# A change to a kernel

A Trainium2 kernel in raw Bass. Each change is traced through the code before it is run; then its result is given, and at the end why.

## The inputs

From the reference program:

~~~python
kernel_name = 'mk_adj_resnorm_d2_adj_r2_476b26'
~~~

The reference program's inputs, by name, type and shape:

~~~text
x: float32 [16, 512, 256]
adj: float32 [16, 512, 512]
L0_gnn_Wv: float32 [256, 256]
L0_gnn_bv: float32 [256]
L0_gnn_aw: float32 [512, 1]
L0_gnn_ab: float32 [1]
L0_gnn_Wk: float32 [3, 256, 256]
L0_gnn_bk: float32 [3, 256]
L1_gnn_W1: float32 [512, 256]
L1_gnn_b1: float32 [512]
L1_gnn_gamma: float32 [512]
L1_gnn_beta: float32 [512]
L1_gnn_W2: float32 [256, 512]
L1_gnn_b2: float32 [256]
~~~

## The kernel

This version passes the check below. Parts that the changes do not touch are left out, as marked.

~~~python
from contextlib import ExitStack
import concourse.bass as bass
from concourse import mybir
P = 128
F32 = mybir.dt.float32
F32R = mybir.dt.float32r
ALU = mybir.AluOpType
ACT = mybir.ActivationFunctionType
AX_X = mybir.AxisListType.X
DMA = 16
class Count:
    def __init__(self, sem, per, unit=1):
        self.sem, self.per, self.unit = sem, per, unit
    def value(self, n, k):
        return (n * self.per + k) * self.unit
class Graph:
    def __init__(self, n, parity):
        self.n, self.parity = n, parity
def wait(engine, count, n, k):
    value = count.value(n, k)
    if isinstance(value, int) and value <= 0:
        return
    engine.wait_ge(count.sem, value)
def gnn_resnorm(nc, x, adj, Wv, bv, aw, ab, Wk, bk, W1, b1, gamma, beta, W2, b2, out):
    G, N, D = x.shape
    HID = W1.shape[0]
    NB, DB, HB = N // P, D // P, HID // P
    EPS = 1e-5
    NEG = 0.2
    DA = D + 2
    LN_STEPS = 2 * NB + 2
    assert N == 512 and HID == 512 and D == 256 and G % 2 == 0
    with ExitStack() as ctx:
        def sb(name, shape, dt=F32):
            return ctx.enter_context(nc.sbuf_tensor(name, shape, dt))
        def sem(name):
            return ctx.enter_context(nc.semaphore(name))
        def per_graph(name, per, unit=1):
            return Count(sem(name), per, unit)
        ident = sb("ident", [P, P])
        wa_hi, wa_lo = (sb(f"wa_{s}", [P, DB, DA], F32R) for s in ("hi", "lo"))
# ... lines 42 to 44 left out
        score_const = sb("score_const", [P, 2])
# ... lines 46 to 50 left out
        small = sb("small", [P, 16])
# ... lines 52 to 91 left out
        pb = [ctx.enter_context(nc.psum_tensor(f"pb{i}", [P, 512], F32)) for i in range(4)]
        pc = [ctx.enter_context(nc.psum_tensor(f"pc{i}", [P, 512], F32)) for i in range(4)]
        bank_xt = [pb[0], pb[1]]
        bank_a = [pb[2], pb[3], pb[0], pb[1]]
        bank_si = pb[2]
        bank_adj = [pb[0], pb[1], pb[3], pb[2]]
        bank_l0 = pb
        M_ORDER = (2, 3, 0, 1)
        bank_l1 = [pc[2], pc[3], pc[0], pc[1]]
        ident_done = sem("ident_done")
        score_in, wk_in, w1_in, w2_in, rows_in = (
            sem(s) for s in ("score_in", "wk_in", "w1_in", "w2_in", "rows_in"))
        set_dve = sem("set_dve")
        set_act = sem("set_act")
        set_pe = sem("set_pe")
        set_pool = sem("set_pool")
        x_loaded, adj_loaded, w_loaded = (
            per_graph(s, 1, DMA) for s in ("x_loaded", "adj_loaded", "w_loaded"))
        stored = per_graph("stored", 2, DMA)
        xt_ps, proj_a, si_ps, adj_t, proj_b, hop1, hop2 = (
            per_graph(s, k) for s, k in (("xt_ps", DB), ("proj_a", NB), ("si_ps", 1), ("adj_t", NB),
                                         ("proj_b", NB), ("hop1", NB), ("hop2", NB)))
        xt_hi_done, xt_lo_done = per_graph("xt_hi_done", DB), per_graph("xt_lo_done", DB)
        y2_hi_done, y2_lo_done = per_graph("y2_hi_done", NB), per_graph("y2_lo_done", NB)
        scores_done, score_cols, si_rep_done = (
            per_graph("scores_done", NB), per_graph("score_cols", 2), per_graph("si_rep_done", 1))
# ... lines 118 to 148 left out
        wa_f = alpha[:, 0:2, :].rearrange("p a n -> p (a n)")[:, 0:DB * DA].rearrange(
            "p (k c) -> p k c", c=DA)
        wb_f = alpha[:, 2:4, :]
# ... lines 152 to 157 left out
        ab_f = h[:, 2, D:D + 1]
# ... lines 159 to 163 left out
        def f32(ap):
            return ap.bitcast(F32)
        block = ctx.enter_context(nc.Block())
        def all_graphs(engine, steps):
            def run(*graphs):
                for step, g, *rest in steps(*graphs):
                    if g is not None:
                        step(g, *rest)
            def around(n, parity):
                return [Graph(n + k, (parity + k) % 2) for k in (-1, 0, 1, 2)]
            run(None, None, None, Graph(0, 0))
            run(None, None, Graph(0, 0), Graph(1, 1))
            run(None, *around(0, 0)[1:])
            with engine.Fori(0, (G - 4) // 2) as i:
                run(*around(i * 2 + 1, 1))
                run(*around(i * 2 + 2, 0))
            run(*around(G - 3, 1))
            run(*around(G - 2, 0)[:3], None)
            run(*around(G - 1, 1)[:2], None, None)
            run(Graph(G - 1, 1), None, None, None)
        def once(g):
            return g if g is not None and isinstance(g.n, int) and g.n == 0 else None
        def last(g):
            return g if g is not None and isinstance(g.n, int) and g.n == G - 1 else None
        def before_last(g):
            return None if last(g) else g
        @block.sync
        def _(sp):
            def across(row):
                return row.partition_broadcast(P)
            def load_x(n, parity):
                sp.dma_start(x_in[parity][:, :, :],
                             x[bass.ds(n, 1), :, :].rearrange("g (r p) c -> p (g r) c", p=P)
                             ).then_inc(x_loaded.sem, DMA)
            load_x(0, 0)
            sp.dma_start(wv_f, Wv.rearrange("(k p) c -> p k c", p=P)).then_inc(score_in, DMA)
            sp.dma_start(aw_f, across(aw.rearrange("a b -> (a b)"))).then_inc(score_in, DMA)
            sp.dma_start(bv_f, across(bv)).then_inc(score_in, DMA)
            sp.dma_start(ab_f, across(ab)).then_inc(score_in, DMA)
            def load_adj(n):
                sp.dma_start(adj_in[:, :, :],
                             adj[bass.ds(n, 1), :, :].rearrange("g (r p) c -> p (g r) c", p=P)
                             ).then_inc(adj_loaded.sem, DMA)
                sp.dma_start(w_row[:, :], adj[bass.ds(n, 1), 0:1, :].rearrange("g a c -> (g a c)")
                             .partition_broadcast(P)).then_inc(w_loaded.sem, DMA)
            sp.dma_start(wa_f[:, :, 0:D], Wk[2].rearrange("(k p) c -> p k c", p=P)).then_inc(wk_in, DMA)
            sp.dma_start(wb_f[:, :, 0:D], Wk[1].rearrange("(k p) c -> p k c", p=P)).then_inc(wk_in, DMA)
            sp.dma_start(wb_f[:, :, D:2 * D], Wk[0].rearrange("(k p) c -> p k c", p=P)).then_inc(wk_in, DMA)
            load_adj(0)
            sp.dma_start(w1_f, W1.rearrange("(k p) c -> p k c", p=P)).then_inc(w1_in, DMA)
            sp.dma_start(w2_f, W2.rearrange("(k p) c -> p k c", p=P)).then_inc(w2_in, DMA)
            sp.dma_start(gamma_f, across(gamma)).then_inc(w2_in, DMA)
            sp.dma_start(beta_f, across(beta)).then_inc(w2_in, DMA)
            sp.dma_start(bk_f, across(bk.rearrange("a c -> (a c)")).rearrange("p (a c) -> p a c", c=D)
                         ).then_inc(rows_in, DMA)
            sp.dma_start(b1_row[:, :], across(b1)).then_inc(rows_in, DMA)
            sp.dma_start(b2_row[:, :], across(b2)).then_inc(rows_in, DMA)
            def adj_of(g):
                wait(sp, inc_done, g.n - 1, 1)
                wait(sp, dn_sum, g.n - 1, NB)
                load_adj(g.n)
            def x_after(g):
                wait(sp, x_loaded, g.n, 1)
                wait(sp, res_done, g.n - 1, NB)
                load_x(g.n + 1, 1 - g.parity)
            def store(n):
                for s in range(2):
                    wait(sp, out_done, n, 2 * s + 2)
                    sp.dma_start(out[bass.ds(n, 1), s * N // 2:(s + 1) * N // 2, :]
                                 .rearrange("g (r p) c -> p (g r) c", p=P),
                                 y[:, 2 * s:2 * s + 2, :]).then_inc(stored.sem, DMA)
            sp.wait_ge(set_dve, SET_BW)
            x_after(Graph(0, 0))
            adj_of(Graph(1, 1))
# ... lines 238 to 248 left out
            for n in range(G - 3, G):
                store(n)
            wait(sp, stored, G - 1, 2)
        @block.tensor
        def _(pe):
            def product(bank, blocks, signal, ready=None, start=True, stop=True):
                for k, terms in enumerate(blocks):
                    if ready:
                        ready(k)
                    for t, (left, right) in enumerate(terms):
                        last = nc.tensor.matmul(
                            bank[:, 0:right.shape[-1]], left, right, start=(start and k == 0 and t == 0),
                            stop=(stop and k == len(blocks) - 1 and t == len(terms) - 1))
                if stop:
                    last.then_inc(signal, 1)
            def transposes(bank, blocks, signal):
                for t, block_in in enumerate(blocks):
                    last = nc.tensor.transpose(bank[:, t * P:(t + 1) * P], block_in, ident[:, :])
                last.then_inc(signal, 1)
            def cols(ap, k, b):
                return ap[:, k, b * P:(b + 1) * P]
            def transpose_x(g):
                xs = x_in[g.parity]
                wait(pe, x_loaded, g.n, 1)
                for k in range(DB):
                    wait(pe, hop2_read, g.n - 1, 1 + k)
                    transposes(bank_xt[k], [cols(xs, r, k) for r in range(NB)], xt_ps.sem)
            def project_a(g):
                wait(pe, xt_hi_done, g.n, DB)
                wait(pe, xt_lo_done, g.n, DB)
                if once(g):
                    pe.wait_ge(set_dve, SET_WA)
                for r in range(NB):
                    if r < 2:
# ... lines 283 to 286 left out
            def transpose_si(g):
                wait(pe, si_rep_done, g.n, 1)
                wait(pe, y2_lo_done, g.n, 1)
                transposes(bank_si, [si_rep[:, r, :] for r in range(NB)], si_ps.sem)
# ... lines 291 to 299 left out
            def project_b(g):
                if once(g):
                    pe.wait_ge(set_dve, SET_WB)
                for r in range(NB):
                    wait(pe, alpha_done, g.n, bank_adj.index(bank_l0[r]) + 1)
                    product(bank_l0[r], [[(cols(a, k, r), b[:, k, :])
                                          for a, b in ((xt_hi, wb_hi), (xt_hi, wb_lo), (xt_lo, wb_hi))]
                                         for k in range(DB)], proj_b.sem)
            def hop_one(g):
                def split(j):
                    wait(pe, al_hi_done, g.n, j + 1)
                    wait(pe, al_lo_done, g.n, j + 1)
# ... lines 312 to 316 left out
            def hop_two(g):
                def split(j):
                    wait(pe, v_hi_done, g.n, j + 1)
                    wait(pe, v_lo_done, g.n, j + 1)
                for r in range(NB):
                    product(bank_l0[r], [[(cols(a, j, r), b[:, j, :])
                                          for a, b in ((al_hi, v_hi), (al_hi, v_lo), (al_lo, v_hi))]
                                         for j in range(NB)], hop2.sem, split if r == 0 else None)
            def edges_of_x(g):
                def split(c):
                    wait(pe, x1_hi_done, g.n, c + 1)
                    wait(pe, x1_lo_done, g.n, c + 1)
                if once(g):
                    pe.wait_ge(set_dve, SET_END)
                    pe.wait_ge(set_act, SET_ACT_END)
                wait(pe, inc_done, g.n, 1)
                for t, e in enumerate(M_ORDER):
# ... lines 334 to 336 left out
            def nodes_of_m(g):
                def split(t):
                    wait(pe, m_hi_done, g.n, max(t, M_ORDER.index(0)) + 1)
                    wait(pe, m_lo_done, g.n, max(t, M_ORDER.index(0)) + 1)
                wait(pe, inc_t_done, g.n, NB)
                for d in range(DB):
                    product(pc[d], [[(cols(a, e, d), inc_t[g.parity][:, e, :]) for a in (m_hi, m_lo)]
                                    for e in M_ORDER], ut_ps.sem, split if d == 0 else None)
            def hidden(g):
                def terms(c, d):
                    return [(cols(a, d, c), b[:, d, :])
                            for a, b in ((ut_hi, w1t_hi), (ut_hi, w1t_lo), (ut_lo, w1t_hi))]
# ... lines 349 to 358 left out
            def transpose_h(g):
                wait(pe, h_done, g.n, NB)
                for k in range(HB):
                    wait(pe, z_done, g.n, k + 1)
                    transposes(bank_l1[k], [cols(h, c, k) for c in range(NB)], ht_ps.sem)
            def hidden_out(g):
                def split(k):
                    wait(pe, ht_hi_done, g.n, k + 1)
                    wait(pe, ht_lo_done, g.n, k + 1)
                for c in range(NB):
                    product(bank_l1[c], [[(cols(a, k, c), b[:, k, :])
                                          for a, b in ((ht_hi, w2c_hi), (ht_hi, w2c_lo), (ht_lo, w2c_hi))]
                                         for k in range(HB)], hw_ps.sem, split if c == 0 else None)
            def edges_of_hw(g):
                def split(c):
                    wait(pe, hw_hi_done, g.n, c + 1)
                    wait(pe, hw_lo_done, g.n, c + 1)
                for e in range(NB):
                    product(bank_l1[e], [[(cols(inc, c, e), b[:, c, :]) for b in (hw_hi, hw_lo)]
                                         for c in range(NB)], m2_ps.sem, split if e == 0 else None)
            def nodes_of_m2(g):
                def split(e):
                    wait(pe, m2_hi_done, g.n, e + 1)
                    wait(pe, m2_lo_done, g.n, e + 1)
                for c in range(NB):
                    product(bank_l1[c], [[(cols(inc_t[g.parity], e, c), b[:, e, :]) for b in (m_hi, m_lo)]
                                         for e in range(NB)], y_ps.sem, split if c == 0 else None)
            def second_weights(g):
                pe.wait_ge(w1_in, DMA)
                for d in range(DB):
                    transposes(pc[d], [cols(w1_f, k, d) for k in range(HB)], set_pe)
                pe.wait_ge(set_dve, SET_BW)
                for b in range(2):
                    transposes(pc[2 + b], [w2_g[:, o, k * P:(k + 1) * P] for k in (2 * b, 2 * b + 1)
                                           for o in range(DB)], set_pe)
            def beta_row(g):
                pe.wait_ge(set_dve, SET_BW + 1)
                transposes(pc[0], [bw_rep[:, o, :] for o in range(DB)], set_pe)
            pe.wait_ge(ident_done, 2)
            def steps(done, second, first, after):
                return ((edges_of_x, second), (transpose_si, first), (transpose_adj, first, 0, 1),
                        (nodes_of_m, second), (transpose_adj, first, 2, 3),
                        (hidden, second), (project_b, first), (transpose_h, second), (hop_one, first),
                        (second_weights, once(first)), (hidden_out, second), (hop_two, first),
                        (beta_row, once(first)), (transpose_x, after),
                        (edges_of_hw, second), (project_a, after), (nodes_of_m2, second))
            all_graphs(pe, steps)
        @block.scalar
        def _(act):
            def copy(dst, src, signal, scale=1.0):
                nc.scalar.activation(dst, src, ACT.Copy, scale=scale).then_inc(signal, 1)
            def x_hi(g):
                for k in range(DB):
                    wait(act, xt_ps, g.n, k + 1)
                    copy(xt_hi[:, k, :], bank_xt[k][:, :], xt_hi_done.sem)
            def proj_a_hi(g):
                for r in range(NB):
                    wait(act, proj_a, g.n, r + 1)
                    copy(y2_hi[:, r, 0:D], bank_a[r][:, 0:D], y2_hi_done.sem)
            def score_rows(g):
                wait(act, si_ps, g.n, 1)
                wait(act, lrelu_done, g.n - 1, NB)
                copy(si_row[:, :], bank_si[:, :], si_rows.sem)
                copy(si_row2[:, :], bank_si[:, :], si_rows.sem, scale=NEG)
            def exps(g, *blocks):
                for j in blocks:
                    wait(act, lrelu_done, g.n, j + 1)
                    nc.scalar.activation(alpha[:, j, :], alpha[:, j, :], ACT.Exp,
                                         bias=score2[:, j:j + 1]).then_inc(exp_done.sem, 1)
            def incidence_t(g, *blocks):
                for j in blocks:
                    wait(act, adj_t, g.n, j + 1)
                    wait(act, inc_t_done, g.n, j - 1)
                    nc.scalar.activation(sign[:, j % 2, :], bank_adj[j][:, :], ACT.Sign
                                         ).then_inc(sign_done.sem, 1)
                    wait(act, sign_done, g.n, j + 1)
                    if j == 0:
                        wait(act, be_done, g.n - 1, 1)
                    nc.scalar.activation(inc_t[g.parity][:, j, :], sign[:, j % 2, :], ACT.Square,
                                         accum_out=be_count[:, j:j + 1]).then_inc(inc_t_done.sem, 1)
            def alpha_hi(g):
                for j in range(NB):
                    wait(act, alpha_done, g.n, j + 1)
                    copy(al_hi[:, j, :], alpha[:, j, :], al_hi_done.sem)
            def proj_b_out(g):
                for r in range(NB):
                    wait(act, proj_b, g.n, r + 1)
                    if r == 0:
                        wait(act, x1_done, g.n - 1, NB)
                    copy(y10[:, r, :], bank_l0[r][:, :], y10_done.sem)
            def v_part_hi(g):
                for r in range(NB):
                    wait(act, v_done, g.n, r + 1)
                    copy(v_hi[:, r, :], y10[:, r, 0:D], v_hi_done.sem)
            def x1_part_hi(g):
                wait(act, m_ps, g.n - 1, NB)
                for r in range(NB):
                    wait(act, x1_done, g.n, r + 1)
                    copy(x1_hi[:, r, :], x1[:, r, :], x1_hi_done.sem)
            def m_part_hi(g):
                for t, e in enumerate(M_ORDER):
                    wait(act, m_ps, g.n, t + 1)
                    wait(act, be_done, g.n, 2)
                    copy(m_hi[:, e, :], pc[e][:, 0:D], m_hi_done.sem, scale=be[g.parity][:, e:e + 1])
            def ut_part_hi(g, d):
                wait(act, ut_ps, g.n, d + 1)
                copy(ut_hi[:, d, :], pc[d][:, :], ut_hi_done.sem)
            def result(g):
                wait(act, shift2_done, g.n, 1)
                for c in range(NB):
                    nc.scalar.activation(y[:, c, :], y[:, c, :], ACT.Identity, bias=shift2[:, c:c + 1],
                                         scale=rstd2[:, c:c + 1]).then_inc(out_done.sem, 1)
            def relu_h(g):
                for c in range(NB):
                    wait(act, z_done, g.n, c + 1)
                    nc.scalar.activation(h[:, c, :], h[:, c, :], ACT.Relu).then_inc(h_done.sem, 1)
            def ht_part_hi(g):
                for k in range(HB):
                    wait(act, ht_ps, g.n, k + 1)
                    copy(ht_hi[:, k, :], bank_l1[k][:, :], ht_hi_done.sem)
            def hw_part_hi(g):
                for c in range(NB):
                    wait(act, hw_done, g.n, c + 1)
                    copy(hw_hi[:, c, :], hw[:, c, :], hw_hi_done.sem)
            def m2_part_hi(g):
                for e in range(NB):
                    wait(act, m2_ps, g.n, e + 1)
                    copy(m_hi[:, e, :], bank_l1[e][:, 0:D], m2_hi_done.sem, scale=be[g.parity][:, e:e + 1])
            def first_weights(g):
                act.wait_ge(wk_in, 3 * DMA)
                copy(wb_hi[:, :, :], wb_f, set_act)
                act.wait_ge(set_dve, SET_SCORE)
                copy(wa_hi[:, :, :], wa_f, set_act)
            def second_weights(g):
                for d in range(DB):
                    act.wait_ge(set_pe, d + 1)
                    copy(w1t_hi[:, d, :], pc[d][:, :], set_act)
                for b in range(2):
                    act.wait_ge(set_pe, DB + b + 1)
                    copy(w2c_hi[:, 2 * b:2 * b + 2, :], pc[2 + b][:, :].rearrange("p (k c) -> p k c", c=D),
                         set_act)
            def beta_row(g):
                act.wait_ge(set_pe, DB + 3)
                copy(bw_row[:, :], pc[0][:, 0:D], set_act)
            def steps(done, second, first, after):
                return ((m_part_hi, second), (score_rows, first), (incidence_t, first, 0),
                        (ut_part_hi, second, 0), (exps, first, 0), (ut_part_hi, second, 1),
                        (incidence_t, first, 1), (exps, first, 1, 2, 3), (incidence_t, first, 2, 3),
                        (alpha_hi, first), (relu_h, second), (proj_b_out, first),
                        (ht_part_hi, second), (result, done), (v_part_hi, first),
                        (second_weights, once(first)), (hw_part_hi, second), (beta_row, once(first)),
                        (x_hi, after), (first_weights, once(after)), (m2_part_hi, second),
                        (x1_part_hi, first), (proj_a_hi, after))
            all_graphs(act, steps)
        @block.vector
        def _(dve):
            def lo_of(dst, src, hi, signal):
                nc.vector.tensor_tensor(dst, src, f32(hi), ALU.subtract).then_inc(signal, 1)
            def x_lo(g, k):
                wait(dve, xt_hi_done, g.n, k + 1)
                lo_of(xt_lo[:, k, :], bank_xt[k][:, :], xt_hi[:, k, :], xt_lo_done.sem)
            def proj_a_lo(g):
                for r in range(NB):
                    wait(dve, y2_hi_done, g.n, r + 1)
                    nc.vector.tensor_tensor(scores[:, r, :], bank_a[r][:, D:DA], score_const[:, :],
                                            ALU.add).then_inc(scores_done.sem, 1)
                    lo_of(y2_lo[:, r, :], bank_a[r][:, 0:D], y2_hi[:, r, 0:D], y2_lo_done.sem)
                wait(dve, scores_done, g.n, NB)
# ... lines 527 to 530 left out
                nc.vector.tensor_scalar(score2[:, :], scores[:, :, 0], NEG, None, ALU.mult
                                        ).then_inc(score_cols.sem, 1)
            def lrelu(g, *blocks):
                wait(dve, si_rows, g.n, 2)
                wait(dve, score_cols, g.n, 2)
                for j in blocks:
                    if j == 0:
                        wait(dve, dn_sum, g.n - 1, NB)
                    nc.vector.scalar_tensor_tensor(alpha[:, j, :], si_row[:, :], score8[:, j:j + 1],
                                                   si_row2[:, :], ALU.add, ALU.max).then_inc(lrelu_done.sem, 1)
            def alphas(g):
                for j in range(NB):
                    wait(dve, exp_done, g.n, j + 1)
                    wait(dve, sign_done, g.n, j + 1)
                    nc.vector.tensor_tensor(alpha[:, j, :], bank_adj[j][:, :], alpha[:, j, :],
                                            ALU.mult).then_inc(alpha_done.sem, 1)
            def first_hop(g):
                for r in range(NB):
                    wait(dve, hop1, g.n, r + 1)
                    nc.vector.tensor_scalar(rowsum[:, r:r + 1], bank_l0[r][:, D:D + 1], 1e-12, None,
                                            ALU.add).then_inc(rowinv_done.sem, 1)
                    wait(dve, rowinv_done, g.n, 2 * r + 1)
                    nc.vector.reciprocal(rowinv[:, r:r + 1], rowsum[:, r:r + 1]).then_inc(rowinv_done.sem, 1)
                    wait(dve, rowinv_done, g.n, 2 * r + 2)
                    nc.vector.scalar_tensor_tensor(y10[:, r, 0:D], bank_l0[r][:, 0:D], rowinv[:, r:r + 1],
                                                   y10[:, r, 0:D], ALU.mult, ALU.add).then_inc(v_done.sem, 1)
            def second_hop(g, *rows):
                wait(dve, bias_done, g.n, 1)
                for r in rows:
# ... lines 560 to 568 left out
            def moments(g, src, made, stats, mean_var, var, ln, r):
# ... lines 570 to 575 left out
                if r == NB - 1:
                    wait(dve, ln, g.n, 2 * NB - 1)
                    nc.vector.tensor_scalar(var[:, 0:r], mean_var[:, 0:r, 1], EPS, None,
                                            ALU.add).then_inc(ln.sem, 1)
                    nc.vector.bn_aggr(mean_var[:, r, :], stats[:, r, :]).then_inc(ln.sem, 1)
                    wait(dve, ln, g.n, 2 * NB + 1)
                    nc.vector.tensor_scalar(var[:, r:r + 1], mean_var[:, r, 1:2], EPS, None,
                                            ALU.add).then_inc(ln.sem, 1)
            def normalise(g, dst, src, mean_var, rstd, done):
                for r in range(NB):
                    nc.vector.tensor_scalar(dst(r), src(r), mean_var[:, r, 0:1], rstd[:, r:r + 1],
                                            ALU.subtract, ALU.mult).then_inc(done.sem, 1)
            def x1_out(g):
                wait(dve, rstd0_done, g.n, 1)
                wait(dve, x1_b2_done, g.n - 1, 2)
                normalise(g, lambda r: x1[:, r, :], lambda r: y10[:, r, D:2 * D], moments0, rstd0, x1_done)
            def incidence(g):
                wait(dve, m2_ps, g.n - 1, NB)
                wait(dve, adj_loaded, g.n, 1)
                nc.vector.tensor_scalar(inc[:, :, :], adj_in[:, :, :], 0.0, None,
                                        ALU.not_equal).then_inc(inc_done.sem, 1)
            def degree_sums(g, r):
                wait(dve, adj_loaded, g.n, 1)
                wait(dve, w_loaded, g.n, 1)
                wait(dve, al_lo_done, g.n, NB)
                nc.vector.scalar_tensor_tensor(alpha[:, r, :], adj_in[:, r, :], 0.0, w_row[:, :],
                                               ALU.not_equal, ALU.mult,
                                               accum_out=deg[:, 0, r:r + 1]).then_inc(dn_sum.sem, 1)
            def degree_inverses(g):
                total, no_edge, safe, inverse = (deg[:, i, :] for i in range(4))
                wait(dve, dn_sum, g.n, NB)
# ... lines 607 to 617 left out
            def edge_inverses(g):
                wait(dve, inc_t_done, g.n, NB)
                nc.vector.tensor_scalar(be_max[:, :], be_count[:, :], 1.0, None, ALU.max
                                        ).then_inc(be_done.sem, 1)
                wait(dve, be_done, g.n, 1)
                nc.vector.reciprocal(be[g.parity][:, :], be_max[:, :]).then_inc(be_done.sem, 1)
            def m_part_lo(g):
                for t, e in enumerate(M_ORDER):
                    wait(dve, m_hi_done, g.n, t + 1)
                    nc.vector.scalar_tensor_tensor(m_lo[:, e, :], pc[e][:, 0:D], be[g.parity][:, e:e + 1],
                                                   f32(m_hi[:, e, :]), ALU.mult, ALU.subtract
                                                   ).then_inc(m_lo_done.sem, 1)
            def ut_part_lo(g, d):
                wait(dve, ut_hi_done, g.n, d + 1)
                lo_of(ut_lo[:, d, :], pc[d][:, :], ut_hi[:, d, :], ut_lo_done.sem)
            def z_out(g):
                wait(dve, dn_step, g.n, 5)
                for c in range(NB):
                    wait(dve, z_ps, g.n, c + 1)
                    nc.vector.scalar_tensor_tensor(h[:, c, :], bank_l1[c][:, :], dn[g.parity][:, c:c + 1],
                                                   b1_row[:, :], ALU.mult, ALU.add).then_inc(z_done.sem, 1)
            def h_moments(g, *blocks):
                for c in blocks:
                    moments(g, h[:, c, :], h_done, stats1, moments1, var1, ln1, c)
            def ht_part_lo(g):
                for k in range(HB):
                    wait(dve, ht_hi_done, g.n, k + 1)
                    lo_of(ht_lo[:, k, :], bank_l1[k][:, :], ht_hi[:, k, :], ht_lo_done.sem)
            def hw_out(g, c):
                wait(dve, rstd1_done, g.n, 1)
                if once(g):
                    dve.wait_ge(set_act, SET_ACT_END)
                wait(dve, hw_ps, g.n, c + 1)
                nc.vector.scalar_tensor_tensor(hw[:, c, :], bank_l1[c][:, 0:D], rstd1[:, c:c + 1],
                                               bw_row[:, :], ALU.mult, ALU.add).then_inc(hw_done.sem, 1)
            def m2_part_lo(g):
                for e in range(NB):
                    wait(dve, m2_hi_done, g.n, e + 1)
                    nc.vector.scalar_tensor_tensor(m_lo[:, e, :], bank_l1[e][:, 0:D], be[g.parity][:, e:e + 1],
                                                   f32(m_hi[:, e, :]), ALU.mult, ALU.subtract
                                                   ).then_inc(m2_lo_done.sem, 1)
            def y_out(g, c):
                if c == 0:
                    wait(dve, x1_b2_done, g.n, 2)
                    wait(dve, stored, g.n - 1, 2)
                wait(dve, y_ps, g.n, c + 1)
                nc.vector.scalar_tensor_tensor(y[:, c, :], bank_l1[c][:, 0:D], dn[g.parity][:, c:c + 1],
                                               x1_b2[:, c, :], ALU.mult, ALU.add
                                               ).then_inc(y_done.sem, 1)
            def y_moments(g, *blocks):
                for c in blocks:
                    moments(g, y[:, c, :], y_done, stats2, moments2, var2, ln2, c)
            def result_shift(g):
                wait(dve, rstd2_done, g.n, 1)
                wait(dve, out_done, g.n - 1, NB)
                nc.vector.scalar_tensor_tensor(shift2[:, :], moments2[:, :, 0], -1.0, rstd2[:, :],
                                               ALU.mult, ALU.mult).then_inc(shift2_done.sem, 1)
            steps_done = [0]
            def then(instruction, wait_for_it=False):
                steps_done[0] += 1
                instruction.then_inc(set_dve, 1)
                if wait_for_it:
                    dve.wait_ge(set_dve, steps_done[0])
            def dot(dst, a, b):
                then(nc.vector.scalar_tensor_tensor(left_over[:, 0:a.shape[-1]], a, 1.0, b, ALU.mult, ALU.mult,
                                                    accum_out=dst), True)
            then(nc.vector.memset(f32(y2_hi[:, :, D:D + 1]), 1.0))
            then(nc.vector.memset(f32(y2_hi[:, :, D + 1:DA]), 0.0))
            then(nc.vector.memset(minus_half[:, :], -0.5))
            def first_weights(g):
                dve.wait_ge(score_in, 4 * DMA)
                for s in range(2):
                    for k in range(DB):
                        dot(wa_f[:, k, D + s:D + s + 1], wv_f[:, k, :], aw_f[:, s * D:(s + 1) * D])
                    dot(small[:, s:s + 1], bv_f, aw_f[:, s * D:(s + 1) * D])
                then(nc.vector.tensor_copy(score_const[:, 0:1], small[:, 0:1]))
                then(nc.vector.tensor_tensor(score_const[:, 1:2], small[:, 1:2], ab_f, ALU.add))
                assert steps_done[0] == SET_SCORE
                dve.wait_ge(set_act, 2)
                then(nc.vector.tensor_tensor(wa_lo[:, :, :], wa_f, f32(wa_hi[:, :, :]), ALU.subtract))
                then(nc.vector.tensor_tensor(wb_lo[:, :, :], wb_f, f32(wb_hi[:, :, :]), ALU.subtract))
                assert steps_done[0] == SET_WB
            def second_weights(g):
                dve.wait_ge(rows_in, 3 * DMA)
                then(nc.vector.tensor_tensor(bk_row[:, :], bk_f[:, 0, :], bk_f[:, 1, :], ALU.add), True)
                then(nc.vector.tensor_tensor(bk_row[:, :], bk_row[:, :], bk_f[:, 2, :], ALU.add), True)
                assert steps_done[0] == SET_BIAS
                dve.wait_ge(w2_in, 3 * DMA)
                for o in range(DB):
                    then(nc.vector.scalar_tensor_tensor(w2_g[:, o, :], w2_f[:, o, :], 1.0, gamma_f, ALU.mult,
                                                        ALU.mult, accum_out=small[:, 4 + o:5 + o]), True)
                    then(nc.vector.tensor_scalar(small[:, 6 + o:7 + o], small[:, 4 + o:5 + o], 1.0 / HID,
                                                 None, ALU.mult), True)
                    then(nc.vector.tensor_scalar(w2_g[:, o, :], w2_g[:, o, :], small[:, 6 + o:7 + o], None,
                                                 ALU.subtract), True)
                for o in range(DB):
                    dot(small[:, 2 + o:3 + o], w2_f[:, o, :], beta_f)
                then(nc.vector.tensor_copy(bw_rep, small[:, 2:4].rearrange("p (a b) -> p a b", b=1)
                                           .to_broadcast([P, DB, P])))
                assert steps_done[0] == SET_BW
            def second_weights_lo(g):
                for d in range(DB):
                    dve.wait_ge(set_act, 3 + d)
                    then(nc.vector.tensor_tensor(w1t_lo[:, d, :], pc[d][:, :], f32(w1t_hi[:, d, :]),
                                                 ALU.subtract))
                for b in range(2):
                    dve.wait_ge(set_act, 5 + b)
                    then(nc.vector.tensor_tensor(w2c_lo[:, 2 * b:2 * b + 2, :],
                                                 pc[2 + b][:, :].rearrange("p (k c) -> p k c", c=D),
                                                 f32(w2c_hi[:, 2 * b:2 * b + 2, :]), ALU.subtract))
                assert steps_done[0] == SET_END
            def steps(done, second, first, after):
                return ((m_part_lo, second), (lrelu, first, 0, 1, 2),
                        (ut_part_lo, second, 0), (lrelu, first, 3), (ut_part_lo, second, 1), (y_moments, before_last(done), 0, 1, 2, 3),
                        (alphas, first), (edge_inverses, first), (second_weights, once(first)),
                        (z_out, second), (h_moments, second, 0, 1), (result_shift, done),
                        (ht_part_lo, second), (h_moments, second, 2, 3), (first_hop, first),
                        (second_weights_lo, once(first)), (hw_out, second, 0), (degree_sums, first, 0), (hw_out, second, 1),
                        (degree_sums, first, 1), (hw_out, second, 2), (degree_sums, first, 2),
                        (hw_out, second, 3), (degree_sums, first, 3), (degree_inverses, first),
                        (second_hop, first, 0, 1, 2), (x_lo, after, 0), (x_lo, after, 1),
                        (first_weights, once(after)),
                        (second_hop, first, 3), (m2_part_lo, second), (incidence, first),
                        (x1_out, first), (y_out, second, 0),
                        (y_moments, last(second), 0), (y_out, second, 1), (y_moments, last(second), 1),
                        (proj_a_lo, after), (y_out, second, 2), (y_moments, last(second), 2),
                        (y_out, second, 3), (y_moments, last(second), 3))
            all_graphs(dve, steps)
        @block.gpsimd
        def _(pool):
            def alpha_lo(g):
                for j in range(NB):
                    wait(pool, al_hi_done, g.n, j + 1)
                    if j == 0:
                        wait(pool, hop2, g.n - 1, NB)
                    nc.gpsimd.tensor_tensor(al_lo[:, j, :], alpha[:, j, :], f32(al_hi[:, j, :]),
                                            ALU.subtract).then_inc(al_lo_done.sem, 1)
            def v_part_lo(g):
                for r in range(NB):
                    wait(pool, v_hi_done, g.n, r + 1)
                    nc.gpsimd.tensor_tensor(v_lo[:, r, :], y10[:, r, 0:D], f32(v_hi[:, r, :]),
                                            ALU.subtract).then_inc(v_lo_done.sem, 1)
            def hw_part_lo(g):
                for c in range(NB):
                    wait(pool, hw_hi_done, g.n, c + 1)
                    nc.gpsimd.tensor_tensor(hw_lo[:, c, :], hw[:, c, :], f32(hw_hi[:, c, :]), ALU.subtract
                                            ).then_inc(hw_lo_done.sem, 1)
            def add_bias(g):
                wait(pool, y10_done, g.n, NB)
                if once(g):
                    pool.wait_ge(set_dve, SET_BIAS)
                nc.gpsimd.tensor_tensor(y10[:, :, D:2 * D], y10[:, :, D:2 * D],
                                        bk_row[:, :].rearrange("p (a c) -> p a c", a=1)
                                        .to_broadcast([P, NB, D]), ALU.add).then_inc(bias_done.sem, 1)
            def inverse_root(g, dst, var, ln, done):
                wait(pool, ln, g.n, LN_STEPS)
                nc.gpsimd.tensor_tensor(dst[:, :], var[:, :], minus_half[:, :], ALU.pow).then_inc(done.sem, 1)
            def root0(g):
                inverse_root(g, rstd0, var0, ln0, rstd0_done)
            def root1(g):
                inverse_root(g, rstd1, var1, ln1, rstd1_done)
            def root2(g):
                inverse_root(g, rstd2, var2, ln2, rstd2_done)
            def x1_part_lo(g):
                for r in range(NB):
                    wait(pool, x1_hi_done, g.n, r + 1)
                    nc.gpsimd.tensor_tensor(x1_lo[:, r, :], x1[:, r, :], f32(x1_hi[:, r, :]),
                                            ALU.subtract).then_inc(x1_lo_done.sem, 1)
            def double_x1(g):
                wait(pool, y_done, g.n - 1, NB)
                wait(pool, x1_done, g.n, NB)
                nc.gpsimd.tensor_tensor(x1_b2[:, :, :], x1[:, :, :], b2_row[:, :].rearrange(
                    "p (a c) -> p a c", a=1).to_broadcast([P, NB, D]), ALU.add).then_inc(x1_b2_done.sem, 1)
                wait(pool, x1_b2_done, g.n, 1)
                nc.gpsimd.tensor_tensor(x1_b2[:, :, :], x1_b2[:, :, :], x1[:, :, :], ALU.add
                                        ).then_inc(x1_b2_done.sem, 1)
            nc.gpsimd.memset(ident[:, :], 0.0).then_inc(ident_done, 1)
            pool.wait_ge(ident_done, 1)
            nc.gpsimd.affine_select(out=ident[:, :], in_=ident[:, :], compare_op=ALU.not_equal, fill=1.0,
                                    base=0, pattern=[[-1, P]], channel_multiplier=1).then_inc(ident_done, 1)
            def steps(done, second, first, after):
                return ((root2, done), (alpha_lo, first), (add_bias, first), (root1, second),
                        (v_part_lo, first), (hw_part_lo, second), (root0, first),
                        (x1_part_lo, first), (double_x1, first))
            all_graphs(pool, steps)
SET_SCORE = 3 + 6 + 2
SET_WA = SET_SCORE + 1
SET_WB = SET_WA + 1
SET_BIAS = SET_WB + 2
SET_BW = SET_BIAS + 6 + 2 + 1
SET_END = SET_BW + 4
SET_ACT_END = 7
_INS = ["x", "adj", "L0_gnn_Wv", "L0_gnn_bv", "L0_gnn_aw", "L0_gnn_ab", "L0_gnn_Wk", "L0_gnn_bk",
        "L1_gnn_W1", "L1_gnn_b1", "L1_gnn_gamma", "L1_gnn_beta", "L1_gnn_W2", "L1_gnn_b2"]
_OUT = ((16, 512, 256), "float32")
def kernel(**inputs):
    import numpy as _np
    import concourse.bacc as _bacc
    from concourse import mybir as _mybir
    from concourse.bass_utils import run_bass_kernel_spmd as _run
    nc = _bacc.Bacc("TRN2", target_bir_lowering=False, num_devices=1)
    arrays, args = {}, []
    for name in _INS:
        a = _np.ascontiguousarray(inputs[name])
        arrays[f"in_{name}"] = a
        args.append(nc.dram_tensor(f"in_{name}", a.shape, _mybir.dt.from_np(a.dtype), kind="ExternalInput").ap())
    shape, dtype = _OUT
    args.append(nc.dram_tensor("out_0", shape, _mybir.dt.from_np(_np.dtype(dtype)), kind="ExternalOutput").ap())
# ... lines 826 to 828 left out
~~~

## The check

Each version is built for the chip and then run in the instruction-level simulator with its race detector on. The run must end, and the outputs must be finite and agree with the reference within bounds. A version can fail by a data race, a semaphore race, a deadlock, NaN or inf, wrong values, a read of memory that it has not written, or a refusal by the build. The simulator fills memory that was never written with NaN and refuses most reads of bytes that still belong to an earlier tile. The race detector takes semaphore waits and drains, with what follows from them, as order. Queue order serves between TensorE's matmuls and transposes, except in the row-tile case below; on another engine it does not order a compute instruction's write after an earlier compute instruction's read, whatever the distance. It also counts as data races, when nothing orders them, two engines on one PSUM bank and 32-partition quadrant, reads included; two matmuls from different row tiles of one tiling mode into one bank and quadrant; and two Pool instructions in which different Q7 cores both read or both write the same 16 partitions, the cores being counted from each operand's start partition. A wait on an engine's compute instruction covers its earlier compute instructions. Most reads of SBUF or PSUM bytes last written under another tensor's name are refused, padding included.

## Change 1, to the kernel above

~~~diff
--- before.py
+++ after.py
@@ -99,8 +99,8 @@
         M_ORDER = (2, 3, 0, 1)
         bank_l1 = [pc[2], pc[3], pc[0], pc[1]]
         ident_done = sem("ident_done")
-        score_in, wk_in, w1_in, w2_in, rows_in = (
-            sem(s) for s in ("score_in", "wk_in", "w1_in", "w2_in", "rows_in"))
+        score_in, wa_in, wb_in, w1_in, w2_in, rows_in = (
+            sem(s) for s in ("score_in", "wa_in", "wb_in", "w1_in", "w2_in", "rows_in"))
         set_dve = sem("set_dve")
         set_act = sem("set_act")
         set_pe = sem("set_pe")
@@ -206,9 +206,9 @@
                              ).then_inc(adj_loaded.sem, DMA)
                 sp.dma_start(w_row[:, :], adj[bass.ds(n, 1), 0:1, :].rearrange("g a c -> (g a c)")
                              .partition_broadcast(P)).then_inc(w_loaded.sem, DMA)
-            sp.dma_start(wa_f[:, :, 0:D], Wk[2].rearrange("(k p) c -> p k c", p=P)).then_inc(wk_in, DMA)
-            sp.dma_start(wb_f[:, :, 0:D], Wk[1].rearrange("(k p) c -> p k c", p=P)).then_inc(wk_in, DMA)
-            sp.dma_start(wb_f[:, :, D:2 * D], Wk[0].rearrange("(k p) c -> p k c", p=P)).then_inc(wk_in, DMA)
+            sp.dma_start(wa_f[:, :, 0:D], Wk[2].rearrange("(k p) c -> p k c", p=P)).then_inc(wa_in, DMA)
+            sp.dma_start(wb_f[:, :, 0:D], Wk[1].rearrange("(k p) c -> p k c", p=P)).then_inc(wb_in, DMA)
+            sp.dma_start(wb_f[:, :, D:2 * D], Wk[0].rearrange("(k p) c -> p k c", p=P)).then_inc(wb_in, DMA)
             load_adj(0)
             sp.dma_start(w1_f, W1.rearrange("(k p) c -> p k c", p=P)).then_inc(w1_in, DMA)
             sp.dma_start(w2_f, W2.rearrange("(k p) c -> p k c", p=P)).then_inc(w2_in, DMA)
@@ -383,10 +383,11 @@
                 for c in range(NB):
                     product(bank_l1[c], [[(cols(inc_t[g.parity], e, c), b[:, e, :]) for b in (m_hi, m_lo)]
                                          for e in range(NB)], y_ps.sem, split if c == 0 else None)
-            def second_weights(g):
+            def transpose_w1(g):
                 pe.wait_ge(w1_in, DMA)
                 for d in range(DB):
                     transposes(pc[d], [cols(w1_f, k, d) for k in range(HB)], set_pe)
+            def transpose_w2(g):
                 pe.wait_ge(set_dve, SET_BW)
                 for b in range(2):
                     transposes(pc[2 + b], [w2_g[:, o, k * P:(k + 1) * P] for k in (2 * b, 2 * b + 1)
@@ -394,13 +395,23 @@
             def beta_row(g):
                 pe.wait_ge(set_dve, SET_BW + 1)
                 transposes(pc[0], [bw_rep[:, o, :] for o in range(DB)], set_pe)
+            def keep_warm(g, products):
+                for _ in range(products):
+                    nc.tensor.transpose(pc[3][:, 0:P], ident[:, :], ident[:, :])
             pe.wait_ge(ident_done, 2)
             def steps(done, second, first, after):
+                if once(after):
+                    return ((keep_warm, after, 12), (transpose_x, after), (keep_warm, after, 20),
+                            (project_a, after))
+                if once(first):
+                    return ((transpose_si, first), (transpose_adj, first, 0, 1, 2, 3), (keep_warm, first, 20),
+                            (project_b, first), (transpose_w1, first), (hop_one, first),
+                            (transpose_w2, first), (hop_two, first), (transpose_x, after),
+                            (beta_row, first), (project_a, after))
                 return ((edges_of_x, second), (transpose_si, first), (transpose_adj, first, 0, 1),
                         (nodes_of_m, second), (transpose_adj, first, 2, 3),
                         (hidden, second), (project_b, first), (transpose_h, second), (hop_one, first),
-                        (second_weights, once(first)), (hidden_out, second), (hop_two, first),
-                        (beta_row, once(first)), (transpose_x, after),
+                        (hidden_out, second), (hop_two, first), (transpose_x, after),
                         (edges_of_hw, second), (project_a, after), (nodes_of_m2, second))
             all_graphs(pe, steps)
         @block.scalar
@@ -485,14 +496,17 @@
                     wait(act, m2_ps, g.n, e + 1)
                     copy(m_hi[:, e, :], bank_l1[e][:, 0:D], m2_hi_done.sem, scale=be[g.parity][:, e:e + 1])
             def first_weights(g):
-                act.wait_ge(wk_in, 3 * DMA)
+                act.wait_ge(wa_in, DMA)
+                copy(wa_hi[:, :, 0:D], wa_f[:, :, 0:D], set_act)
+                act.wait_ge(set_dve, SET_COLS)
+                copy(wa_hi[:, :, D:DA], wa_f[:, :, D:DA], set_act)
+                act.wait_ge(wb_in, 2 * DMA)
                 copy(wb_hi[:, :, :], wb_f, set_act)
-                act.wait_ge(set_dve, SET_SCORE)
-                copy(wa_hi[:, :, :], wa_f, set_act)
-            def second_weights(g):
+            def w1_hi(g):
                 for d in range(DB):
                     act.wait_ge(set_pe, d + 1)
                     copy(w1t_hi[:, d, :], pc[d][:, :], set_act)
+            def w2_hi(g):
                 for b in range(2):
                     act.wait_ge(set_pe, DB + b + 1)
                     copy(w2c_hi[:, 2 * b:2 * b + 2, :], pc[2 + b][:, :].rearrange("p (k c) -> p k c", c=D),
@@ -501,13 +515,20 @@
                 act.wait_ge(set_pe, DB + 3)
                 copy(bw_row[:, :], pc[0][:, 0:D], set_act)
             def steps(done, second, first, after):
+                if once(after):
+                    return ((x_hi, after), (first_weights, after), (proj_a_hi, after))
+                if once(first):
+                    return ((score_rows, first), (incidence_t, first, 0), (exps, first, 0),
+                            (incidence_t, first, 1), (exps, first, 1, 2, 3), (incidence_t, first, 2, 3),
+                            (alpha_hi, first), (proj_b_out, first), (w1_hi, first), (v_part_hi, first),
+                            (w2_hi, first), (x_hi, after), (beta_row, first), (x1_part_hi, first),
+                            (proj_a_hi, after))
                 return ((m_part_hi, second), (score_rows, first), (incidence_t, first, 0),
                         (ut_part_hi, second, 0), (exps, first, 0), (ut_part_hi, second, 1),
                         (incidence_t, first, 1), (exps, first, 1, 2, 3), (incidence_t, first, 2, 3),
                         (alpha_hi, first), (relu_h, second), (proj_b_out, first),
                         (ht_part_hi, second), (result, done), (v_part_hi, first),
-                        (second_weights, once(first)), (hw_part_hi, second), (beta_row, once(first)),
-                        (x_hi, after), (first_weights, once(after)), (m2_part_hi, second),
+                        (hw_part_hi, second), (x_hi, after), (m2_part_hi, second),
                         (x1_part_hi, first), (proj_a_hi, after))
             all_graphs(act, steps)
         @block.vector
@@ -544,8 +565,8 @@
                     wait(dve, sign_done, g.n, j + 1)
                     nc.vector.tensor_tensor(alpha[:, j, :], bank_adj[j][:, :], alpha[:, j, :],
                                             ALU.mult).then_inc(alpha_done.sem, 1)
-            def first_hop(g):
-                for r in range(NB):
+            def first_hop(g, *rows):
+                for r in rows:
                     wait(dve, hop1, g.n, r + 1)
                     nc.vector.tensor_scalar(rowsum[:, r:r + 1], bank_l0[r][:, D:D + 1], 1e-12, None,
                                             ALU.add).then_inc(rowinv_done.sem, 1)
@@ -689,12 +710,17 @@
                 for s in range(2):
                     for k in range(DB):
                         dot(wa_f[:, k, D + s:D + s + 1], wv_f[:, k, :], aw_f[:, s * D:(s + 1) * D])
+                assert steps_done[0] == SET_COLS
+                for step, part in ((1, slice(0, D)), (2, slice(D, DA))):
+                    dve.wait_ge(set_act, step)
+                    then(nc.vector.tensor_tensor(wa_lo[:, :, part], wa_f[:, :, part],
+                                                 f32(wa_hi[:, :, part]), ALU.subtract))
+                assert steps_done[0] == SET_WA
+                for s in range(2):
                     dot(small[:, s:s + 1], bv_f, aw_f[:, s * D:(s + 1) * D])
                 then(nc.vector.tensor_copy(score_const[:, 0:1], small[:, 0:1]))
                 then(nc.vector.tensor_tensor(score_const[:, 1:2], small[:, 1:2], ab_f, ALU.add))
-                assert steps_done[0] == SET_SCORE
-                dve.wait_ge(set_act, 2)
-                then(nc.vector.tensor_tensor(wa_lo[:, :, :], wa_f, f32(wa_hi[:, :, :]), ALU.subtract))
+                dve.wait_ge(set_act, 3)
                 then(nc.vector.tensor_tensor(wb_lo[:, :, :], wb_f, f32(wb_hi[:, :, :]), ALU.subtract))
                 assert steps_done[0] == SET_WB
             def second_weights(g):
@@ -715,28 +741,37 @@
                 then(nc.vector.tensor_copy(bw_rep, small[:, 2:4].rearrange("p (a b) -> p a b", b=1)
                                            .to_broadcast([P, DB, P])))
                 assert steps_done[0] == SET_BW
-            def second_weights_lo(g):
+            def w1_lo(g):
                 for d in range(DB):
-                    dve.wait_ge(set_act, 3 + d)
+                    dve.wait_ge(set_act, 4 + d)
                     then(nc.vector.tensor_tensor(w1t_lo[:, d, :], pc[d][:, :], f32(w1t_hi[:, d, :]),
                                                  ALU.subtract))
+            def w2_lo(g):
                 for b in range(2):
-                    dve.wait_ge(set_act, 5 + b)
+                    dve.wait_ge(set_act, 6 + b)
                     then(nc.vector.tensor_tensor(w2c_lo[:, 2 * b:2 * b + 2, :],
                                                  pc[2 + b][:, :].rearrange("p (k c) -> p k c", c=D),
                                                  f32(w2c_hi[:, 2 * b:2 * b + 2, :]), ALU.subtract))
                 assert steps_done[0] == SET_END
             def steps(done, second, first, after):
+                if once(after):
+                    return ((x_lo, after, 0), (x_lo, after, 1), (first_weights, after), (proj_a_lo, after))
+                if once(first):
+                    return ((incidence, first), (lrelu, first, 0, 1, 2, 3), (alphas, first),
+                            (edge_inverses, first), (second_weights, first), (w1_lo, first),
+                            (first_hop, first, 0), (degree_sums, first, 0), (first_hop, first, 1),
+                            (degree_sums, first, 1), (first_hop, first, 2), (degree_sums, first, 2),
+                            (first_hop, first, 3), (degree_sums, first, 3), (w2_lo, first),
+                            (second_hop, first, 0, 1, 2, 3), (x_lo, after, 0), (x_lo, after, 1),
+                            (x1_out, first), (degree_inverses, first), (proj_a_lo, after))
                 return ((m_part_lo, second), (lrelu, first, 0, 1, 2),
                         (ut_part_lo, second, 0), (lrelu, first, 3), (ut_part_lo, second, 1), (y_moments, before_last(done), 0, 1, 2, 3),
-                        (alphas, first), (edge_inverses, first), (second_weights, once(first)),
+                        (alphas, first), (edge_inverses, first),
                         (z_out, second), (h_moments, second, 0, 1), (result_shift, done),
-                        (ht_part_lo, second), (h_moments, second, 2, 3), (first_hop, first),
-                        (second_weights_lo, once(first)), (hw_out, second, 0), (degree_sums, first, 0), (hw_out, second, 1),
+                        (ht_part_lo, second), (h_moments, second, 2, 3), (first_hop, first, 0, 1, 2, 3), (hw_out, second, 0), (degree_sums, first, 0), (hw_out, second, 1),
                         (degree_sums, first, 1), (hw_out, second, 2), (degree_sums, first, 2),
                         (hw_out, second, 3), (degree_sums, first, 3), (degree_inverses, first),
                         (second_hop, first, 0, 1, 2), (x_lo, after, 0), (x_lo, after, 1),
-                        (first_weights, once(after)),
                         (second_hop, first, 3), (m2_part_lo, second), (incidence, first),
                         (x1_out, first), (y_out, second, 0),
                         (y_moments, last(second), 0), (y_out, second, 1), (y_moments, last(second), 1),
@@ -800,13 +835,13 @@
                         (v_part_lo, first), (hw_part_lo, second), (root0, first),
                         (x1_part_lo, first), (double_x1, first))
             all_graphs(pool, steps)
-SET_SCORE = 3 + 6 + 2
-SET_WA = SET_SCORE + 1
-SET_WB = SET_WA + 1
+SET_COLS = 3 + 4
+SET_WA = SET_COLS + 2
+SET_WB = SET_WA + 2 + 2 + 1
 SET_BIAS = SET_WB + 2
 SET_BW = SET_BIAS + 6 + 2 + 1
 SET_END = SET_BW + 4
-SET_ACT_END = 7
+SET_ACT_END = 8
 _INS = ["x", "adj", "L0_gnn_Wv", "L0_gnn_bv", "L0_gnn_aw", "L0_gnn_ab", "L0_gnn_Wk", "L0_gnn_bk",
         "L1_gnn_W1", "L1_gnn_b1", "L1_gnn_gamma", "L1_gnn_beta", "L1_gnn_W2", "L1_gnn_b2"]
 _OUT = ((16, 512, 256), "float32")
~~~

### Trace

1. The diff, hunk by hunk.
   - Semaphores: `wk_in` splits into `wa_in` and `wb_in`.
   - SP: the wa load increments `wa_in`; both wb loads increment `wb_in`.
   - PE: `second_weights` becomes `transpose_w1` (pc[0], pc[1]) and `transpose_w2` (pc[2], pc[3]); `keep_warm` writes `pc[3][:, 0:P]`; two special step lists.
   - ACT: `first_weights` makes three copies (wa_hi 0:D, wa_hi D:DA, wb_hi); `w1_hi` and `w2_hi`; two special lists.
   - DVE: `first_hop` takes rows; `first_weights` is reordered, with wa_lo in two parts before the `small`/`score_const` work; `w1_lo` and `w2_lo` wait on set_act 4+d and 6+b; two special lists, with `incidence` first for graph 0.
   - Constants: SET_COLS 7, SET_WA 9, SET_WB 14, SET_ACT_END 8.

2. Which runs take the new lists? `run(None, None, None, Graph(0, 0))` has `once(after)` true. The second run has first = Graph(0,0), after = Graph(1,1), so it takes the second list. The third run has second = Graph(0,0), first = 1, after = 2, so it takes the general list. In the Fori, `n` is not an int. In both special runs done and second are None, so dropping their steps loses no graph's work.

3. Counts of set_dve: 3 memsets, 4 dots = 7 = SET_COLS; two wa_lo parts = 9 = SET_WA; two dots 11, `score_const` writes 12 and 13, wb_lo 14 = SET_WB. SET_BIAS is 16, SET_BW 25, SET_END 29. The asserts hold.
   Counts of set_act: wa 1, cols 2, wb 3, w1 4 and 5, w2 6 and 7, beta 8 = SET_ACT_END. The DVE waits 4+d and 6+b match.
   Counts of set_pe: 2, 4, then 5, which meets `DB + 3`.

4. DMA semaphores: `wa_in` gets one transfer and is waited at 16. `wb_in` gets two and is waited at 32, the full total. Neither wait can be met by a partial mixture.

5. Does the first run hang? DVE does x_lo (needs x_hi), then dots to 7, then waits for set_act 1. ACT reaches copy 1 after x_hi and `wa_in`, without a DVE step. Copy 2 needs set_dve 7, already issued. Copy 3 needs only `wb_in`. PE waits for xt_hi, xt_lo and set_dve 9. No cycle appears.

6. The wa bytes: ACT copy 1 reads columns 0:D while dots write columns D and D+1; these are disjoint. Copy 2 waits for set_dve 7, which follows all four column dots. The DVE read for wa_lo 0:D comes after set_act 1, which itself follows `wa_in`. wb_lo follows set_act 3 and so both wb loads. `lrelu` later overwrites alpha, of which wa_f and wb_f are views; its waits `si_rows` 2 (ACT, later than the copies) and `score_cols` 2 (DVE, later than wb_lo) order those writes.

7. keep_warm: nothing reads its pc[3] output. In the first two runs pc[3] has no reader before `transpose_w2`, whose write is another TensorE one. `ident` is complete through `ident_done` 2. A square fp32 transpose into one bank is the same form as the other transposes. The later readers of pc[3] wait for set_pe 4.

8. Removed wait: the old order was the `score_const` writes, then `dve.wait_ge(set_act, 2)`, where ACT's second copy followed `act.wait_ge(set_dve, SET_SCORE)`, with SET_SCORE = 11 covering both `score_const` writes. That round trip also ordered them before later DVE instructions. What does it now?
   The new lines are
   `then(nc.vector.tensor_copy(score_const[:, 0:1], small[:, 0:1]))` (12) and
   `then(nc.vector.tensor_tensor(score_const[:, 1:2], small[:, 1:2], ab_f, ALU.add))` (13), neither with `wait_for_it`. Then `dve.wait_ge(set_act, 3)`. ACT's third copy has behind it `wb_in` 32 and set_dve 7; nothing of 12 or 13. wb_lo (14) is also issued without a wait.

9. The reader is in `proj_a_lo` for graph 0, next in the DVE list: `wait(dve, y2_hi_done, g.n, r + 1)`, then `tensor_tensor(scores[:, r, :], bank_a[r][:, D:DA], score_const[:, :], ALU.add)`. At r = 0 the wait is y2_hi_done ≥ 1. That comes from ACT `proj_a_hi`, after proj_a 1 from PE. PE waited for xt_hi_done 2, xt_lo_done 2 and `set_dve, SET_WA` = 9. xt_lo was issued before `first_weights`. So the chain vouches for set_dve 9 and no more; 12 and 13 lie outside it. `project_a` is partly left out (four lines under `if r < 2:`); the printed lines give no wait beyond 9 for the set-up.

10. Might the DVE queue itself order this write and read? The Trainium skill's VectorE page states that the drain between operations does not make a same-engine read after a write safe, and asks for a semaphore. It measured one intervening DVE instruction removing the stale value, and wb_lo does intervene, so the value may well come out right. The check, however, takes semaphore waits and drains as order, not distance. The surrounding code also waits after each `dot` before its result is used. The `score_const` pair therefore stays unordered with its read at r = 0, on every schedule. The later `wait(dve, scores_done, g.n, NB)` comes after these reads.

11. `small[:, 0:2]` itself: dots 10 and 11 pass `True`, so their consumers are ordered.

12. Second run, PSUM: `transpose_w1` writes pc[0] and pc[1]; ACT reads after set_pe 1 and 2, DVE after set_act 4 and 5. `beta_row` rewrites pc[0] after set_dve 26, the completion of w1_lo d = 0, which itself followed ACT's read. Edges of graph 0 wait for 29 and 8. These banks are in order.

13. Second run, progress: PE `hop_one` needs al_hi and al_lo, fed by `alphas`, ahead of any DVE wait on w1. `transpose_w2` needs 25, given before `first_hop`. `degree_sums` 0 needs al_lo, from Pool. x_lo needs transpose_x of graph 1, whose load follows SET_BW. `beta_row` after transpose_x needs only 26. No cycle appears in the printed lines.

14. `incidence` of graph 0 now runs before `second_weights`, and `beta_row` after transpose_x. Where `w1_f`, `w2_g` and `bw_rep` live is left out, so overlap with `inc` or `x1` cannot be judged.

15. Weighing: counts, banks and progress close. The lost round trip over SET_SCORE leaves the DVE writes of `score_const` unordered with the first DVE read in `proj_a_lo`, in the very first run. That is certain on each schedule and is met before any doubt of step 14. The forecast is a data race on `score_const`.

Verdict before the run: it fails with a data race (chance of passing: 10 in 100).

### Result

The version failed with a data race.

~~~text
RaceCondition: Single-core race (core 0)
READ(score_const) without proper synchronization with prior op WRITE(score_const) which is DVE instruction #14, but this READ is only synchronized with DVE instructions through #13.
Prior Instruction I-4089 : DVE TensorCopy wait:S[set_dve]>=11 out=[dt.float32@score_const_set:[[2, 128], [1, 1]]] in=[dt.float32@small_set:[[16, 128], [1, 1]]]  update:S[set_dve]++1
Current Instruction I-4094 : DVE TensorTensor wait:S[y2_hi_done]>=1 out=[dt.float32@scores_set:[[8, 128], [1, 2]]] in=[dt.float32@pb2_set+256:[[512, 128], [1, 2]], dt.float32@score_const_set:[[2, 128], [1, 2]]] op=AluOpType.add  update:S[scores_done]++1
~~~

## Trying a fix

Steps 8 and 9 found it. The named `TensorCopy` (it waits for `set_dve` 11) is set-up step 12, DVE #14; the `TensorTensor` in `proj_a_lo` is ordered only through #13, dot 11. A repair must complete 12 and 13; waiting at step 13 covers both.

~~~diff
--- before.py
+++ after.py
@@ -720,5 +720,5 @@
                     dot(small[:, s:s + 1], bv_f, aw_f[:, s * D:(s + 1) * D])
                 then(nc.vector.tensor_copy(score_const[:, 0:1], small[:, 0:1]))
-                then(nc.vector.tensor_tensor(score_const[:, 1:2], small[:, 1:2], ab_f, ALU.add))
+                then(nc.vector.tensor_tensor(score_const[:, 1:2], small[:, 1:2], ab_f, ALU.add), True)
                 dve.wait_ge(set_act, 3)
                 then(nc.vector.tensor_tensor(wb_lo[:, :, :], wb_f, f32(wb_hi[:, :, :]), ALU.subtract))
~~~

DVE now waits for `set_dve` 13 before wb_lo, so both writes of `score_const` are complete before `proj_a_lo`. No count moves, and step 13 depends on no later work, so the wait cannot hang. The remaining risk is a hidden second fault: `incidence` now precedes `second_weights`, and `x1_out` no longer follows `beta_row`. If set-up views share bytes with `inc` or `x1` and no wait orders the accesses, a new race will show. Chance of passing: 66 in 100.

The patched version passed the check.

The pass confirms that waiting for set_dve 13 closes the race and that no second fault met the check; the patched version was not run on a chip. It cures the fault and keeps the rest of the change. It gives up the overlap of the two `score_const` writes with the wait for `set_act` 3 and `wb_lo`; a wait in `proj_a_lo` under `once(g)` would keep that, untested. The forecast's doubts over `inc` and `x1` rested on left-out views.

## Why change 1 failed

The check decides it: waits and drains give order on the DVE, queue position does not. Before the change `dve.wait_ge(set_act, 2)` protected these lines, since ACT's second copy had waited for SET_SCORE, which counted both writes. For a chip, the Trainium skill's VectorE page calls for a semaphore but measured that one intervening DVE operation removed the stale read; the `wb_lo` subtraction intervenes, so a right value there is likely, not assured.

The trace in hindsight. Steps 8 and 9 decided it: the removed round trip over SET_SCORE, then the reader in `proj_a_lo`, for which the wait chain from PE ends at set_dve 9. The DVE's own wait after the last dot, which step 11 named, reaches set_dve 11 and still leaves 12 and 13 outside. Steps 9, 13 and 14 touched left-out lines and said so or kept to printed ones. The patched version keeps every other part of the change, so the simulator accepts the progress of steps 5 and 13, the banks of step 12 and the moved `incidence` and `beta_row` doubted in step 14; that settles nothing about a chip.

To carry over. When set-up steps are reordered and a cross-engine wait gets a new threshold, list every read and write of the waiting engine that the old round trip also covered, and find the wait that now orders each before the first later access that conflicts with it. Here that was a DVE write before a DVE read.
